# A change to a kernel

A Trainium2 kernel in Tile. Each change is traced through the code before it is run; then its result is given, and at the end why.

## The inputs

From the reference program:

~~~python
kernel_name = 'mk_flamingo_gated_d2_seqx_r2_a54e1a'
~~~

The reference program's inputs, by name, type and shape:

~~~text
x: float32 [8, 224, 512]
ctx_1024: float32 [8, 750, 512]
mask_BxSxS2_bf1: bool [8, 224, 750]
g_xattn: float32 [2]
g_ffn: float32 [2]
L0_xattn_Wq: float32 [512, 512]
L0_xattn_Wk: float32 [512, 512]
L0_xattn_Wv: float32 [512, 512]
L0_xattn_Wo: float32 [512, 512]
L0_ffn_w1: float32 [2048, 512]
L0_ffn_conv_w: float32 [2048, 1, 3]
L0_ffn_conv_b: float32 [2048]
L0_ffn_w2: float32 [512, 2048]
L1_xattn_Wq: float32 [512, 512]
L1_xattn_Wkv: float32 [512, 1024]
L1_xattn_Wo: float32 [512, 512]
L1_ffn_w_gate: float32 [1408, 512]
L1_ffn_w_up: float32 [1408, 512]
L1_ffn_w_down: float32 [512, 1408]
~~~

## The kernel

This version passes the check below. Parts that the changes do not touch are left out, as marked.

~~~python
from contextlib import ExitStack
import concourse.bass as bass
import concourse.tile as tile
from concourse import mybir
from concourse.masks import make_identity
F32 = mybir.dt.float32
BF16 = mybir.dt.bfloat16
U8 = mybir.dt.uint8
I32 = mybir.dt.int32
AF = mybir.ActivationFunctionType
ALU = mybir.AluOpType
AX = mybir.AxisListType
B, S, D = 8, 224, 512
M = 750
TP = 112
TF = 128
NF = B * S // TF
NT = S // TP
KC = D // 128
MH = M // 2
CP = 125
NKT = M // CP
HID0 = 2048
NC0 = HID0 // 128
HID1 = 1408
NC1 = HID1 // 128
CW = 352
QW = 704
BLK = 16
EPS = 1e-5
ROUND = 12582912.0
EXPONENT = 0x7F800000
STEP = 1.5 * 2.0**22
DOWN = 1.0 - 2.0**-23
MASKED = 3.0e38
class Net:
    def __init__(self, ctx, tc, t, out):
        self.ctx, self.tc, self.nc, self.t, self.out = ctx, tc, tc.nc, t, out
        self.flip = 0
    def pool(self, stack, name, bufs=1, side=None, space=None):
        kw = {}
        if side is not None:
            kw["side"] = side
        if space is not None:
            kw["space"] = space
        return stack.enter_context(self.tc.tile_pool(name=name, bufs=bufs, **kw))
    def ps(self, tag, shape, dtype=F32):
        pool, bufs = (self.psum, {"m": 2, "t": 1}[tag]) if tag in "mt" else self.core[tag]
        return pool.tile(shape, dtype, tag=tag, name=f"ps_{tag}", bufs=bufs)
    def psum_pool(self, stack, **tags):
        pool = self.pool(stack, "core", space=bass.MemoryType.PSUM)
        self.core = {tag: (pool, bufs) for tag, bufs in tags.items()}
    def evac(self, dst, src):
        self.flip ^= 1
        if self.flip:
            self.nc.scalar.copy(dst, src)
        else:
            self.nc.vector.tensor_copy(dst, src)
    def setup(self):
        nc, t = self.nc, self.t
        c = self.pool(self.ctx, "const", side="left")
        self.small = self.pool(self.ctx, "small", bufs=4, side="left")
        self.psum = self.pool(self.ctx, "psum", space=bass.MemoryType.PSUM)
        self.ident = c.tile([128, 128], F32, name="ident")
        make_identity(nc, self.ident)
        self.ident16 = c.tile([128, 128], BF16, name="ident16")
        nc.vector.tensor_copy(self.ident16, self.ident)
        self.pick = [c.tile([128, KC, CP], BF16, name=f"pick{n}") for n in range(2)]
        self.spread_r = c.tile([128, KC, 128], BF16, name="spread")
        for g in range(KC):
            for heads, pick in zip((16, 8), self.pick):
                one = c.tile([128, 1], F32, name="one", bufs=2)
                rows = self.ident.rearrange("p (h r) -> p h r", h=heads // KC)
                nc.vector.tensor_reduce(one, rows[:, :, 3 * g : 3 * g + 3], AX.XY, ALU.add)
                nc.vector.tensor_copy(pick[:, g, :], one.to_broadcast([128, CP]))
            own = c.tile([128, 2], F32, name="own", bufs=2)
            rows = self.ident.rearrange("p (h r) -> p h r", h=2)
            nc.vector.tensor_reduce(own, rows[:, :, 12 + 3 * g : 15 + 3 * g], AX.X, ALU.add)
            nc.vector.tensor_copy(
                self.spread_r[:, g, :].rearrange("p (h r) -> p h r", h=2),
                own.unsqueeze(2).to_broadcast([128, 2, 64]),
            )
        self.stat = [
            [c.tile([TP, NT, 128], BF16, name=f"stat{layer}_{n}") for n in range(2)]
# ... lines 85 to 88 left out
        self.ones = c.tile([128, 128], F32, name="ones")
        nc.gpsimd.memset(self.ones, 1.0)
        self.neghalf = c.tile([128, NT], F32, name="neghalf")
        nc.gpsimd.memset(self.neghalf, -0.5)
        graw = c.tile([128, 4], F32, name="graw")
        nc.sync.dma_start(out=graw, in_=t["gates"])
        self.gate = c.tile([128, 4], F32, name="gate")
        nc.scalar.activation(self.gate, graw, AF.Tanh)
        self.cw = c.tile([128, NC0, 3], F32, name="cw")
        self.cb = c.tile([128, NC0], F32, name="cb")
# ... lines 99 to 101 left out
        self.mid = [dram.tile([S, D], F32, name=f"mid{b}") for b in range(B)]
        self.last = dram.tile([B * S, D], F32, name="last")
        self.wd = dram.tile([128, NC1, D], F32, name="wd_quantized")
        self.xp = self.pool(self.ctx, "x", side="left")
    def load_x(self, src):
        x = self.xp.tile([TP, NT, D], F32, name="x", bufs=3)
        self.nc.sync.dma_start(out=x, in_=src.rearrange("(t p) d -> p t d", p=TP))
        return x
    def store_x(self, dst, x):
        self.nc.sync.dma_start(out=dst.rearrange("(t p) d -> p t d", p=TP), in_=x)
    def norm_stats(self, x):
        nc = self.nc
        mv = self.small.tile([TP, NT, 2], F32, name="mv")
        for i in range(NT):
            st = self.small.tile([TP, 6], F32, name="st")
            nc.vector.bn_stats(st, x[:, i, :])
            nc.vector.bn_aggr(mv[:, i, :], st)
        ve = self.small.tile([TP, NT], F32, name="ve")
        nc.vector.tensor_scalar(ve, mv[:, :, 1], EPS, None, ALU.add)
        rstd = self.small.tile([TP, NT], F32, name="rstd")
        nc.gpsimd.tensor_tensor(rstd, ve, self.neghalf[:TP], ALU.pow)
        return mv, rstd
    def normed(self, pool, x, i, mv, rstd):
        xn = pool.tile([TP, D], F32, name="xn")
        self.nc.vector.tensor_scalar(
            xn, x[:, i, :], mv[:, i, 0:1], rstd[:, i : i + 1], ALU.subtract, ALU.mult
        )
        return xn
    def transposed(self, dst, src, i):
        nc = self.nc
        half = src.dtype == BF16
        pt = self.ps("t", [128, KC, TP], BF16 if half else F32)
        ident = self.ident16 if half else self.ident
        for k in range(KC):
            nc.tensor.transpose(pt[:, k, :], src[:, k * 128 : (k + 1) * 128], ident[:TP, :TP])
        nc.scalar.copy(dst[:, :, i * TP : (i + 1) * TP], pt)
    def diagonals(self, cols):
        diags = []
        for col in cols:
            diags.append(self.small.tile([TP, TP], F32, name="diag", bufs=2))
            self.nc.vector.tensor_scalar(diags[-1], self.ident[:TP, :TP], col, None, ALU.mult)
        return diags
    def spread(self, dst, diags):
        nc = self.nc
        pb = self.ps("t", [128, S])
        for i, diag in enumerate(diags):
            nc.tensor.matmul(
                pb[:, i * TP : (i + 1) * TP], lhsT=self.ones[:TP, :], rhs=diag, start=True, stop=True
            )
        nc.scalar.copy(dst, pb)
    def pin(self):
        last = {}
        for ins in list(self.nc.cur_bb.bb.instructions):
            if ins.engine not in (
                mybir.EngineType.PE,
                mybir.EngineType.DVE,
                mybir.EngineType.Activation,
            ):
                continue
            if ins.engine in last:
                self.tc.add_manual_dep(
                    ins,
                    last[ins.engine].name,
                    mybir.DependencyInfo(
                        mybir.DependencyClass.NoSync, mybir.DependencyReason.DATA
                    ),
                    reason="traced order",
                )
            last[ins.engine] = ins
    def piece(self, queues):
# ... lines 172 to 182 left out
        return None
    def fill(self, us, *queues):
        while self.owed < us and self.piece(queues) is not None:
            pass
        self.owed = max(self.owed - us, 0)
    def pace(self, us, *queues):
        while self.behind < us and self.piece(queues) is not None:
            if self.apart:
                break
    def finish(self, queue):
        while self.piece([queue]) is not None:
            pass
        self.owed = 0
    def weight(self, name, ap):
        w = self.wpool.tile([128, KC, D], F32, name=name)
        self.nc.sync.dma_start(out=w, in_=ap.rearrange("(k p) e -> p k e", p=128))
        self.w[name] = w
    def load_ctx(self, n, c):
        ctx_b = self.t["ctx"][n % B].rearrange("(k p) m -> p k m", p=128)
        cx = self.att.tile([128, KC, MH], F32, name="cx", bufs=2)
        self.nc.sync.dma_start(out=cx, in_=ctx_b[:, :, c * MH : (c + 1) * MH])
        self.jobs.setdefault(n, {"b": n % B, "cx": []})["cx"].append(cx)
    def load_rest(self, n):
        b, job = n % B, self.jobs[n]
        job["x"] = self.load_x(self.t["x"][b] if n < B else self.mid[b])
        if n >= B:
            job["raw"] = self.load_masks(b)
    def keys(self, n, c, g):
        nc, job = self.nc, self.jobs[n]
        if "kT" not in job:
            job["kT"] = [
                self.att.tile([128, M], F32, name="kT", bufs=2 * KC) for _ in range(KC)
# ... lines 215 to 228 left out
    def queries(self, n):
        nc, pool, job = self.nc, self.att, self.jobs[n]
# ... lines 231 to 233 left out
        xnT = pool.tile([128, KC, S], F32, name="xnT")
# ... lines 235 to 239 left out
        qT = job["qT"] = pool.tile([128, KC, S], F32, name="qT", bufs=2)
        for g0 in range(0, KC, 2):
# ... lines 242 to 255 left out
    def keys_queries(self, n):
        q = self.queries(n)
        for c in range(2):
            for g in range(KC):
                yield from self.keys(n, c, g)
                if (c, g) in ((0, 0), (0, 1), (0, 3), (1, 0), (1, 1)):
                    yield next(q)
                if (c, g) == (1, 2):
                    yield from q
    def values(self, n):
        nc, job = self.nc, self.jobs[n]
        v = job["v"] = []
        for j in range(NKT):
            v.append(self.att.tile([CP, D], F32, name="v", bufs=NKT))
            c, at = divmod(j * CP, MH)
            pv = self.ps("m", [CP, D])
            for k in range(KC):
                nc.tensor.matmul(
                    pv,
                    lhsT=job["cx"][c][:, k, at : at + CP],
                    rhs=self.w["wv"][:, k, :],
                    start=k == 0,
                    stop=k == KC - 1,
                )
                if k < KC - 1:
                    yield 0.86, 0
            self.copy(v[j], pv)
            if n + 1 < 2 * B:
                if j % (NKT // 2) == NKT // 2 - 1:
                    self.load_ctx(n + 1, c)
                if j == NKT // 2 - 1:
                    self.load_rest(n + 1)
            yield 0.86, 0
    def project_out(self, n):
        nc, job = self.nc, self.jobs[n]
        x, aT = job["x"], job["aT"]
        for i in range(NT):
            po = self.ps("m", [TP, D])
            for g in range(KC):
                nc.tensor.matmul(
                    po,
                    lhsT=aT[:, g, i * TP : (i + 1) * TP],
                    rhs=self.w["wo"][:, g, :],
                    start=g == 0,
                    stop=g == KC - 1,
                )
                if g < KC - 1:
                    yield 0.86, 0
            xi = x[:, i, :]
            gcol = n // B
            nc.vector.scalar_tensor_tensor(
                xi, po, self.gate[:TP, gcol : gcol + 1], xi, ALU.mult, ALU.add
            )
            yield 0.86, 0.9
        if n >= B:
            b = job["b"]
            self.store_x(self.last[b * S : (b + 1) * S, :], x)
    def stat_rows(self, n, val):
        nc, pool = self.nc, self.att
        per, some = val.shape[2:]
        st = self.stat[n // B][n % 2]
        rows = st.rearrange("p t (h r) -> p t h r", h=per)[:, :, :, : 3 * some]
        rows = rows.rearrange("p t h (n c) -> p t h n c", c=3)
        left = val
        for part in range(3):
            piece = rows[:, :, :, :, part]
            nc.vector.tensor_copy(piece, left)
            if part < 2:
                rest = pool.tile([TP, NT, per, some], F32, name="rest", bufs=2)
# ... lines 325 to 327 left out
        def transposed():
            pt = self.ps("t", [128, NT, TP], BF16)
            for i in range(NT):
                nc.tensor.transpose(pt[:, i, :], st[:, i, :], self.ident16[:TP, :TP])
            sT = pool.tile([128, S], BF16, name="sT", bufs=2)
            nc.vector.tensor_copy(sT, pt.rearrange("p t q -> p (t q)"))
            return sT
        return transposed
    def weights_minus_max(self, heads, pick, sT, start):
        nc = self.nc
        for score, r, g, _, _ in heads:
            nc.tensor.matmul(
                score,
                lhsT=pick[r, g, :],
                rhs=sT[r, :].unsqueeze(1).to_broadcast([r.stop - r.start, 2, S]),
                start=start,
                stop=False,
            )
        for j in range(2):
            for score, r, _, q, k in heads:
                nc.tensor.matmul(
                    score[:, j * S : (j + 1) * S],
                    lhsT=k[r, j * CP : (j + 1) * CP],
                    rhs=q[r, :],
                    start=False,
                    stop=j == 1,
                )
    def attention16(self, n, early, late, beside):
        nc, pool, job = self.nc, self.att, self.jobs[n]
        kT, qT = job["kT"], job["qT"]
        rows = [slice(h * 32, (h + 1) * 32) for h in range(4)]
        part = pool.tile([TP, NT, KC, 4, 2], F32, name="part")
# ... lines 360 to 362 left out
                    sc = self.ps("quad", [TP, 4, 512])
# ... lines 364 to 380 left out
        val = pool.tile([TP, NT, KC, 4], F32, name="val")
# ... lines 382 to 391 left out
        sT = transposed()
        self.fill(0.7, late)
        self.behind = 0
        aT = job["aT"] = pool.tile([128, KC, S], F32, name="aT")
        for g in range(KC):
            pa = self.ps("pa", [128, 2, S])
            for j0 in range(0, NKT, 2):
                pw = self.ps("quad", [CP, 4, 512])
# ... lines 400 to 404 left out
                p = pool.tile([CP, 4, 2 * S], F32, name="p", bufs=2)
# ... lines 406 to 422 left out
            inv = pool.tile([128, 2, S], F32, name="inv")
# ... lines 424 to 427 left out
    def load_masks(self, b):
        nc, t = self.nc, self.t
        raws = []
        for i in range(NT):
            raws.append(self.att.tile([TP, M], U8, name="mraw", bufs=2))
            nc.sync.dma_start(out=raws[i], in_=t["mask"][b, i * TP : (i + 1) * TP, :])
        rawT = self.att.tile([CP, NKT, S], U8, name="mrawT")
        nc.sync.dma_start(out=rawT, in_=t["maskT"][b].rearrange("(j p) q -> p j q", p=CP))
        return raws, rawT
    def masks(self, raws, rawT):
        nc = self.nc
        masks = []
        for raw in raws:
            mb = self.att.tile([TP, 2, MH], BF16, name="mbias", bufs=2)
            nc.gpsimd.tensor_scalar(
                mb.rearrange("p c k -> p (c k)"), raw, -1.0, MASKED, ALU.add, ALU.mult
            )
            masks.append(mb)
        maskT = self.att.tile([CP, NKT, S], BF16, name="maskT")
        nc.gpsimd.tensor_scalar(maskT, rawT, -1.0, MASKED, ALU.add, ALU.mult)
        return masks, maskT
    def attention8(self, n, early, late, beside):
        self.copy = self.nc.vector.tensor_copy
        nc, pool, job = self.nc, self.att, self.jobs[n]
        kT, qT = job["kT"], job["qT"]
        rows = [slice(h * 64, (h + 1) * 64) for h in range(2)]
        masks, maskT = self.masks(*job["raw"])
        val = pool.tile([TP, NT, 2, 2, KC], F32, name="val8")
        total = pool.tile([TP, NT, 2, KC], F32, name="total")
        for g in range(KC):
            for i in range(NT):
                sc = self.ps("quad", [TP, 4, 512])
                for c in range(2):
                    for h, r in enumerate(rows):
                        nc.tensor.matmul(
                            sc[:, 2 * h + c, :MH],
                            lhsT=qT[r, g, i * TP : (i + 1) * TP],
                            rhs=kT[g][r, c * MH : (c + 1) * MH],
                            start=True,
                            stop=True,
                        )
                for h in range(2):
                    src = sc[:, 2 * h : 2 * h + 2, :MH]
                    mx = self.small.tile([TP, 1], F32, name="mx")
                    nc.vector.tensor_tensor_reduce(
                        out=src,
                        in0=src,
                        in1=masks[i],
                        scale=1.0,
                        scalar=-MASKED,
                        op0=ALU.add,
                        op1=ALU.max,
                        accum_out=mx,
                    )
                    nm = val[:, i, h, 0, g : g + 1]
                    nc.vector.tensor_scalar(nm, mx, -1.0e38, -1.0, ALU.max, ALU.mult)
                    nc.scalar.activation(
                        src, src, AF.Exp, bias=nm, accum_out=total[:, i, h, g : g + 1]
                    )
                self.fill(4.9, early, late)
                if g > 1 if n <= B + 1 else g < 2 and n == 2 * B - 1:
                    self.behind = 0
                    self.pace(0.1, beside)
        nc.vector.reciprocal(val[:, :, :, 1, :], total)
        transposed = self.stat_rows(n, val.rearrange("p t h w g -> p t h (w g)"))
        self.finish(early)
        self.copy = nc.scalar.copy
        self.fill(4.0, late)
        sT = transposed()
        self.fill(0.7, late)
        self.behind = -3.5 if n > B + 1 else 0
        aT = job["aT"] = pool.tile([128, KC, S], F32, name="aT")
        for g0 in range(0, KC, 2):
            heads = [(g, h, rows[h]) for g in (g0, g0 + 1) for h in range(2)]
            pi = self.ps("t", [128, 2, S])
            for g in range(g0, g0 + 2):
                nc.tensor.matmul(
                    pi[:, g - g0, :], lhsT=self.spread_r[:, g, :], rhs=sT, start=True, stop=True
                )
            inv = pool.tile([128, 2, S], F32, name="inv")
            nc.vector.tensor_copy(inv, pi)
            pa = self.ps("pa", [128, 2, S])
            for j0 in range(0, NKT, 2):
                pw = self.ps("quad", [CP, 4, 512])
                for at in range(4):
                    nc.tensor.matmul(
                        pw[:, at, : 2 * S],
                        lhsT=self.ident16[:CP, :CP],
                        rhs=maskT[:, j0 : j0 + 2, :],
                        start=True,
                        stop=False,
                    )
                self.weights_minus_max(
                    [
                        (pw[:, at, : 2 * S], r, g, qT[:, g, :], kT[g][:, j0 * CP : (j0 + 2) * CP])
                        for at, (g, h, r) in enumerate(heads)
                    ],
                    self.pick[1], sT, False,
                )
                p = pool.tile([CP, 4, 2 * S], F32, name="p", bufs=2)
                nc.scalar.activation(p, pw[:, :, : 2 * S], AF.Exp)
                if self.behind > 0:
                    self.behind = max(self.behind - 6.5, 0)
                if n < 2 * B - 1:
                    self.pace(3.0 if n == B else 1.0, beside)
                self.fill({B: 4.5, 2 * B - 1: 4.7}.get(n, 2.3), late)
                self.pace(6.0 if n == B else 1.0, beside)
                for j in (j0, j0 + 1):
                    for at, (g, h, r) in enumerate(heads):
                        col = g * 128 + h * 64
                        nc.tensor.matmul(
                            pa[r, g - g0, :],
                            lhsT=job["v"][j][:, col : col + 64],
                            rhs=p[:, at, (j - j0) * S : (j - j0 + 1) * S],
                            start=j == 0 and g == g0,
                            stop=j == NKT - 1 and g > g0,
                        )
            nc.vector.tensor_tensor(aT[:, g0 : g0 + 2, :], pa, inv, ALU.mult)
        self.finish(late)
    def ternary(self, stage, dst, src):
        nc = self.nc
        part = self.small.tile([128, 8], F32, name="part", bufs=2)
        pieces = []
        for i in range(8):
            pieces.append(stage.tile([128, HID0 // 2], F32, name="wst", bufs=8))
            nc.sync.dma_start(out=pieces[i], in_=src(i))
        for i in range(8):
            nc.vector.tensor_reduce(
                part[:, i : i + 1], pieces[i], AX.X, ALU.add, apply_absolute_value=True
            )
            yield 0, 1.2
        psum = self.ps("t", [128, 8])
        nc.tensor.matmul(psum, lhsT=self.ones, rhs=part, start=True, stop=True)
        tot = self.small.tile([128, 1], F32, name="wtot", bufs=2)
        nc.vector.tensor_reduce(tot, psum, AX.X, ALU.add)
        mean = stage.tile([128, 1], F32, name="wmean", bufs=2)
        nc.vector.tensor_scalar(mean, tot, 1.0 / (D * HID0), 1e-5, ALU.mult, ALU.max)
        inv = self.small.tile([128, 1], F32, name="winv", bufs=2)
        nc.vector.reciprocal(inv, mean)
        for i in range(8):
            ch = pieces[i]
            nc.vector.tensor_scalar(ch, ch, inv, 1.0, ALU.mult, ALU.min)
            nc.vector.tensor_scalar(ch, ch, -1.0, ROUND, ALU.max, ALU.add)
            nc.vector.tensor_scalar(dst(i), ch, ROUND, None, ALU.subtract)
            yield 0, 1.9
        return mean
    def ffn0_weights(self, pool, stage):
        t = self.t
        self.w1 = pool.tile([128, KC, HID0], BF16, name="w1")
        self.w2 = pool.tile([128, NC0, D], BF16, name="w2")
        w2 = self.w2.rearrange("p (i c) e -> p i (c e)", c=4)
        def piece(i):
            return i // 2, slice(i % 2 * (HID0 // 2), (i % 2 + 1) * (HID0 // 2))
        def at(m, i):
            r, cols = piece(i)
            return m[:, r, cols]
        def src(m, i):
            r, cols = piece(i)
            return t[m][r * 128 : (r + 1) * 128, cols]
# ... lines 587 to 589 left out
        self.worth1 = pool.tile([128, 1], F32, name="worth1")
        nc.vector.tensor_scalar(self.worth1, m1, 1.0 / 127.0, None, ALU.mult)
        self.worth2 = pool.tile([128, 1], F32, name="worth2")
# ... lines 593 to 595 left out
    def ffn0_setup(self, pool):
        self.hp = [pool.tile([128, 2, S + 2], F32, name=f"hp{i}") for i in range(2)]
        for h in self.hp:
            self.nc.gpsimd.memset(h, 0.0)
    def row_scales(self, most, least, worth):
        nc = self.nc
        mc = self.small.tile([TP, 1], F32, name="mc")
        nc.vector.tensor_scalar(mc, most, least, None, ALU.max)
        rc = self.small.tile([TP, 1], F32, name="rc")
        nc.vector.reciprocal(rc, mc)
        up = self.small.tile([TP, 1], F32, name="up")
        nc.vector.tensor_scalar(up, rc, 127.0, None, ALU.mult)
        down = self.small.tile([TP, 1], F32, name="down", bufs=6)
        nc.vector.tensor_tensor(down, mc, worth[:TP], ALU.mult)
        return up, down
    def ffn0(self, pool, n):
        nc, job = self.nc, self.jobs[n]
# ... lines 613 to 615 left out
        xqT = pool.tile([128, KC, S], BF16, name="xqT")
        downs, xqs = [], []
        for i in range(NT):
            xn = self.normed(pool, x, i, mv, rstd)
            most = self.small.tile([TP, 1], F32, name="most")
# ... lines 621 to 624 left out
            xqs.append(pool.tile([TP, D], BF16, name="xq", bufs=2))
# ... lines 626 to 632 left out
        bc = pool.tile([128, S], F32, name="bc")
# ... lines 634 to 636 left out
        hs = job["hs"] = pool.tile([128, NC0, S], F32, name="hs")
        mx = pool.tile([128, 2, S], F32, name="hmx")
        top = mx[:, 0, :]
        ys = {}
        def product(g):
# ... lines 642 to 654 left out
            y = ys[g] = pool.tile([128, 2, S], F32, name="y", bufs=3)
# ... lines 656 to 664 left out
        def taps(g):
            hp, y = self.hp[g % len(self.hp)], ys[g]
            for c in range(2):
                for tap, at in ((0, 0), (2, 2)):
                    nc.vector.scalar_tensor_tensor(
                        y[:, c, :],
                        hp[:, c, at : at + S],
                        self.cw[:, 2 * g + c, tap : tap + 1],
                        y[:, c, :],
                        ALU.mult,
                        ALU.add,
                    )
# ... lines 677 to 711 left out
        most = [self.small.tile([TP, 1], F32, name="most") for _ in range(NT)]
# ... lines 713 to 722 left out
        uc = pool.tile([128, S], F32, name="bc")
# ... lines 724 to 728 left out
        for c in range(0, NC0, 4):
# ... lines 730 to 733 left out
            nc.vector.tensor_scalar(
                hq[:, part, :S], hs[:, part, :], ROUND, -ROUND, ALU.add, ALU.add
            )
            yield 0, 1.7
    def ffn0_out(self, n, banks="t"):
        nc, job = self.nc, self.jobs[n]
        x, hq = job["x"], job["hq"]
        for i in range(NT):
            po = self.ps(banks[i % len(banks)], [TP, D])
            for c in range(NC0):
                nc.tensor.matmul(
                    po,
                    lhsT=hq[:, c, i * TP : (i + 1) * TP],
# ... lines 747 to 749 left out
                )
                if c % 4 == 3 and c < NC0 - 1:
                    yield 0.86, 0
            xi = x[:, i, :]
            nc.vector.scalar_tensor_tensor(xi, po, job["downs"][i], xi, ALU.mult, ALU.add)
            yield 0.86, 0.9
        self.store_x(self.mid[job["b"]], x)
    def fp4(self, pool, dst, src, n, bufs=1):
        nc = self.nc
        rows, nb = src.shape[0], n // BLK
        def new(name, width):
            most = D if n <= D else QW
            full = most * width // n
            return pool.tile([rows, full], F32, name=f"{name}{most}", bufs=bufs)[:, :width]
        def blocks(ap):
            return ap.rearrange("p (b k) -> p b k", k=BLK)
        def wide(ap):
            return ap.unsqueeze(2).to_broadcast([rows, nb, BLK])
        most, scale, inv = (new(f"q_{x}", nb) for x in ("most", "scale", "inv"))
        nc.vector.tensor_reduce(most, blocks(src), AX.X, ALU.max, apply_absolute_value=True)
        nc.vector.tensor_scalar(scale, most, 1.0 / 6.0, 1e-12, ALU.mult, ALU.max)
        nc.vector.reciprocal(inv, scale)
        a, e = new("q_a", n), new("q_e", n)
        nc.vector.scalar_tensor_tensor(
            blocks(a), blocks(src), DOWN, wide(inv), ALU.mult, ALU.mult
        )
        nc.vector.tensor_scalar(
            e.bitcast(I32), a.bitcast(I32), EXPONENT, None, ALU.bitwise_and
        )
        nc.vector.tensor_scalar(e, e, 1.0, STEP, ALU.max, ALU.mult)
        nc.vector.tensor_tensor(a, a, e, ALU.add)
        nc.vector.tensor_tensor(a, a, e, ALU.subtract)
        nc.gpsimd.tensor_tensor(blocks(dst), blocks(a), wide(scale), ALU.mult)
    def fp4_weights(self, work, puts):
        nc = self.nc
        pieces = [
            (put, src, r, c0, min(D, n_cols - c0))
            for put, src, n_rows, n_cols in puts
            for r in range(n_rows // 128)
            for c0 in range(0, n_cols, D)
        ]
        def load(n):
            _, src, r, c0, width = pieces[n]
            raw = work.tile([128, D], F32, name="wraw", bufs=2)[:, :width]
            nc.sync.dma_start(out=raw, in_=src[r * 128 : (r + 1) * 128, c0 : c0 + width])
            return raw
        def transposed(n, q):
            put, _, r, c0, width = pieces[n]
            nk = width // 128
            pt = self.ps("t", [128, nk, 128])
            for k in range(nk):
                nc.tensor.transpose(pt[:, k, :], q[:, k * 128 : (k + 1) * 128], self.ident)
            put(pt, c0 // 128, r)
        raw = load(0)
        for n in range(len(pieces)):
            ahead = load(n + 1) if n + 1 < len(pieces) else None
            q = work.tile([128, D], F32, name="wq4", bufs=2)[:, : pieces[n][-1]]
            self.fp4(work, q, raw, pieces[n][-1])
            yield 0, 4.0
            if n:
                transposed(n - 1, before)
                yield 0.45, 0
            raw, before = ahead, q
        transposed(len(pieces) - 1, q)
    def kept(self, dst):
        def put(pt, k, r):
            self.evac(dst[:, k : k + pt.shape[1], r * 128 : (r + 1) * 128], pt)
        return put
    def sent(self, work, dst):
        def put(pt, k, r):
            nk = pt.shape[1]
            some = work.tile([128, 4, 128], F32, name="wsome", bufs=2)
            self.evac(some[:, :nk, :], pt)
            self.nc.sync.dma_start(
                out=dst[:, k : k + nk, r * 128 : (r + 1) * 128], in_=some[:, :nk, :]
            )
        return put
    def ffn1_in(self, work, f, x, xn, xqT, bufs):
        nc = self.nc
        nc.sync.dma_start(out=x, in_=self.last[f * TF : (f + 1) * TF, :])
        st = self.small.tile([TF, 6], F32, name="st1")
        nc.vector.bn_stats(st, x)
        mv = self.small.tile([TF, 2], F32, name="mv1")
        nc.vector.bn_aggr(mv, st)
        ve = self.small.tile([TF, 1], F32, name="ve1")
        nc.vector.tensor_scalar(ve, mv[:, 1:2], EPS, None, ALU.add)
        rstd = self.small.tile([TF, 1], F32, name="rstd1")
        nc.gpsimd.tensor_tensor(rstd, ve, self.neghalf[:, 0:1], ALU.pow)
        yield 0, 1.2
        nc.vector.tensor_scalar(xn, x, mv[:, 0:1], rstd, ALU.subtract, ALU.mult)
        self.fp4(work, xn, xn, D, bufs)
        yield 0, 5.0
        pt = self.ps("t", [128, KC, TF])
        for k in range(KC):
            nc.tensor.transpose(pt[:, k, :], xn[:, k * 128 : (k + 1) * 128], self.ident)
        self.evac(xqT, pt)
        yield 0.45, 0
    def ffn1_hidden(self, xqT, h, gate, banks):
        nc = self.nc
        for c0 in range(0, HID1, CW):
            pg, pu = banks()
            for ps, wt in ((pg, self.wg), (pu, self.wu)):
                for k in range(KC):
                    nc.tensor.matmul(
                        ps[:, :CW],
                        lhsT=xqT[:, k, :],
                        rhs=wt[:, k, c0 : c0 + CW],
                        start=k == 0,
                        stop=k == KC - 1,
                    )
                    if ps is pg or k < KC - 1:
                        yield 0.6, 0
            th = gate()
            nc.scalar.activation(th, pg[:, :CW], AF.Tanh, scale=0.5)
            nc.vector.scalar_tensor_tensor(th, th, 1.0, pg[:, :CW], ALU.add, ALU.mult)
            nc.vector.scalar_tensor_tensor(
                h[:, c0 : c0 + CW], th, 0.5, pu[:, :CW], ALU.mult, ALU.mult
            )
            yield 0.6, 1.2
    def ffn1_out(self, pool, f, x, h, wd):
        nc = self.nc
        hqT = pool.tile([128, NC1, TF], F32, name="hqT", bufs=2)
        for k0 in range(0, NC1, 4):
            nk = min(4, NC1 - k0)
            pt = self.ps("th", [128, nk, TF])
            for k in range(k0, k0 + nk):
                nc.tensor.transpose(pt[:, k - k0, :], h[:, k * 128 : (k + 1) * 128], self.ident)
            self.evac(hqT[:, k0 : k0 + nk, :], pt)
        po = self.ps("m", [TF, D])
        for k in range(NC1):
            nc.tensor.matmul(
                po, lhsT=hqT[:, k, :], rhs=wd[:, k, :], start=k == 0, stop=k == NC1 - 1
            )
        y = pool.tile([TF, D], F32, name="yout", bufs=2)
        nc.vector.scalar_tensor_tensor(y, po, self.gate[:, 3:4], x, ALU.mult, ALU.add)
        nc.sync.dma_start(out=self.out[f * TF : (f + 1) * TF, :], in_=y)
    def ffn1_first(self, work):
        some = self.wpool.tile([128, KC, D], F32, name="wk")
        flat = self.wpool.tile([128, KC * D], F32, name="wq")
        self.head = {
            "x": [some[:, i, :] for i in range(3)],
            "xn": some[:, 3, :],
            "h": [flat[:, :HID1]],
            "xqT": flat[:, HID1 : HID1 + D].rearrange("p (k t) -> p k t", k=KC),
        }
        h = self.head
        yield from self.ffn1_in(work, 0, h["x"][0], h["xn"], h["xqT"], 1)
    def ffn1_head(self, work, beside):
        h = self.head
        flat = self.wpool.tile([128, KC * D], F32, name="wv")
        h["h"].append(flat[:, :HID1])
        def quantized(h):
            for c0 in range(0, HID1, D):
                part = h[:, c0 : min(c0 + D, HID1)]
                self.fp4(work, part, part, part.shape[1])
                yield 0, 4.0
        for f in range(2):
            ahead = self.ffn1_in(work, f + 1, h["x"][f + 1], h["xn"], h["xqT"], 1)
            for i, cost in enumerate(
                self.ffn1_hidden(
                    h["xqT"],
                    h["h"][f],
                    lambda: flat[:, HID1 : HID1 + CW],
                    lambda: [self.ps("m", [TF, CW]) for _ in range(2)],
                )
            ):
                yield cost
                if i % 8 == 7 and i < 16:
                    yield next(ahead)
            yield from ahead
            if f == 0:
                beside.append(quantized(h["h"][f]))
    def ffn1(self, pool, wd):
        def quantized(h):
            for c0 in range(0, HID1, QW):
                self.fp4(pool, h[:, c0 : c0 + QW], h[:, c0 : c0 + QW], QW, bufs=2)
        def banks():
            ps = self.ps("big", [TF, 2, 512])
            return ps[:, 0, :], ps[:, 1, :]
        x, h, xqT = self.head["x"], self.head["h"], self.head["xqT"]
        waiting = [(0, x[0], h[0]), (1, x[1], h[1])]
        x = x[2]
        quantized(h[1])
        for f in range(2, NF):
            h = pool.tile([TF, HID1], F32, name="h", bufs=3)
            for _ in self.ffn1_hidden(
                xqT, h, lambda: pool.tile([TF, CW], F32, name="gth", bufs=2), banks
            ):
                pass
            waiting.append((f, x, h))
            if f + 1 < NF:
                x = pool.tile([TF, D], F32, name="xf", bufs=5)
                xn = pool.tile([TF, D], F32, name="xn1", bufs=2)
                xqT = pool.tile([128, KC, TF], F32, name="xqT1", bufs=2)
                for _ in self.ffn1_in(pool, f + 1, x, xn, xqT, 2):
                    pass
            quantized(h)
            self.ffn1_out(pool, *waiting.pop(0), wd)
        for tile_ in waiting:
            self.ffn1_out(pool, *tile_, wd)
    def run(self):
        t = self.t
        self.setup()
        self.owed, self.behind, self.jobs, self.w = 0, 0, {}, {}
        self.copy = self.nc.scalar.copy
        right, w0 = ExitStack(), ExitStack()
        self.wpool = self.pool(self.ctx, "attw", side="right")
        self.att = self.pool(right, "att", side="right")
        self.psum_pool(right, quad=1, pa=1)
        w0pool = self.pool(w0, "ffn0w", side="left")
        stage_stack = ExitStack()
        sources = (
            {"wk": t["L0_Wk"], "wq": t["L0_Wq"], "wv": t["L0_Wv"], "wo": t["L0_Wo"]},
# ... lines 963 to 973 left out
        for name in ("wq", "wv", "wo"):
            self.weight(name, sources[0][name])
        beside = [self.ffn0_weights(w0pool, self.pool(stage_stack, "stage", side="left"))]
        self.finish([self.keys(0, 0, g) for g in range(KC)] + [self.queries(0), self.keys(0, 1, 0)])
        prep = ExitStack()
        def last_weights():
            w0.close()
            w1pool = self.pool(self.ctx, "ffn1w", side="left")
            self.wg = w1pool.tile([128, KC, HID1], F32, name="wg")
            self.wu = w1pool.tile([128, KC, HID1], F32, name="wu")
            self.ppool = self.pool(prep, "prep", side="left")
            yield from self.fp4_weights(
                self.ppool,
                (
                    (self.kept(self.wg), t["w_gate"], HID1, D),
                    (self.kept(self.wu), t["w_up"], HID1, D),
                    (self.sent(self.ppool, self.wd), t["w_down"], D, HID1),
                ),
            )
        for n in range(2 * B):
            early, late = [self.values(n)], []
            if n == 0:
                early = [self.keys(0, 1, g) for g in range(1, KC)] + early
            if n:
                early.insert(0, self.project_out(n - 1))
            if 2 <= n <= B:
                early.insert(0, self.ffn0_out(n - 2, ("t", "pa")))
            if n + 1 == B:
                self.weight("wk", sources[1]["wk"])
                self.weight("wq", sources[1]["wq"])
            if n == B:
                self.weight("wv", sources[1]["wv"])
            if n == 1:
                stage_stack.close()
                f0pool = self.pool(w0, "ffn0", side="left")
                self.ffn0_setup(f0pool)
            if 1 <= n <= B:
                beside.append(self.ffn0(f0pool, n - 1))
            if n == B:
                beside += [self.ffn0_out(B - 1), last_weights()]
            if n + 1 < 2 * B:
                late.append(self.keys_queries(n + 1))
            else:
                beside.insert(0, self.ffn1_first(self.ppool))
                late.append(self.ffn1_head(self.ppool, beside))
            (self.attention16 if n < B else self.attention8)(n, early, late, beside)
            if n == B:
                self.weight("wo", sources[1]["wo"])
            if n < B:
                self.finish(beside)
        self.finish(beside)
        self.finish([self.project_out(2 * B - 1)])
        self.pin()
        prep.close()
        right.close()
        with ExitStack() as last:
            self.psum_pool(last, big=2, th=1)
            wdpool = self.pool(last, "ffn1d", side="left")
            wd = wdpool.tile([128, NC1, D], F32, name="wd")
            self.nc.sync.dma_start(out=wd, in_=self.wd)
            self.ffn1(self.pool(last, "ffn1", side="right"), wd)
def kernel(
    x,
# ... lines 1037 to 1054 left out
):
# ... lines 1056 to 1058 left out
    def laid(a):
        return np.ascontiguousarray(a)
# ... lines 1061 to 1086 left out
    t = {
        name: nc.dram_tensor(
# ... lines 1089 to 1092 left out
    out = nc.dram_tensor("out_0", (B * S, D), F32, kind="ExternalOutput").ap()
# ... lines 1094 to 1098 left out
~~~

## The check

Each version is built for the chip and then run in the instruction-level simulator with its race detector on. The run must end, and the outputs must be finite and agree with the reference within bounds. A version can fail by a data race, a semaphore race, a deadlock, NaN or inf, wrong values, a read of memory that it has not written, or a refusal by the build. The simulator fills memory that was never written with NaN and refuses most reads of bytes that still belong to an earlier tile. Tile gives a tile its slot at its first write; tiles of one tag take their slots in the order in which the code first writes them, while other ready work may be reordered; a deadlock over slots is found when the kernel is built.

## Change 1, to the kernel above

~~~diff
--- before.py
+++ after.py
@@ -49,7 +49,7 @@
         return pool.tile(shape, dtype, tag=tag, name=f"ps_{tag}", bufs=bufs)
     def psum_pool(self, stack, **tags):
         pool = self.pool(stack, "core", space=bass.MemoryType.PSUM)
-        self.core = {tag: (pool, bufs) for tag, bufs in tags.items()}
+        self.core.update({tag: (pool, bufs) for tag, bufs in tags.items()})
     def evac(self, dst, src):
         self.flip ^= 1
         if self.flip:
@@ -61,6 +61,7 @@
         c = self.pool(self.ctx, "const", side="left")
         self.small = self.pool(self.ctx, "small", bufs=4, side="left")
         self.psum = self.pool(self.ctx, "psum", space=bass.MemoryType.PSUM)
+        self.core = {}
         self.ident = c.tile([128, 128], F32, name="ident")
         make_identity(nc, self.ident)
         self.ident16 = c.tile([128, 128], BF16, name="ident16")
@@ -456,18 +457,18 @@
         total = pool.tile([TP, NT, 2, KC], F32, name="total")
         for g in range(KC):
             for i in range(NT):
-                sc = self.ps("quad", [TP, 4, 512])
+                sc = [self.ps("half", [TP, 2, 512]) for _ in rows]
                 for c in range(2):
                     for h, r in enumerate(rows):
                         nc.tensor.matmul(
-                            sc[:, 2 * h + c, :MH],
+                            sc[h][:, c, :MH],
                             lhsT=qT[r, g, i * TP : (i + 1) * TP],
                             rhs=kT[g][r, c * MH : (c + 1) * MH],
                             start=True,
                             stop=True,
                         )
                 for h in range(2):
-                    src = sc[:, 2 * h : 2 * h + 2, :MH]
+                    src = sc[h][:, :, :MH]
                     mx = self.small.tile([TP, 1], F32, name="mx")
                     nc.vector.tensor_tensor_reduce(
                         out=src,
@@ -484,8 +485,8 @@
                     nc.scalar.activation(
                         src, src, AF.Exp, bias=nm, accum_out=total[:, i, h, g : g + 1]
                     )
-                self.fill(4.9, early, late)
-                if g > 1 if n <= B + 1 else g < 2 and n == 2 * B - 1:
+                self.fill(3.85, early, late)
+                if n > B + 1 or g > 1:
                     self.behind = 0
                     self.pace(0.1, beside)
         nc.vector.reciprocal(val[:, :, :, 1, :], total)
@@ -495,54 +496,64 @@
         self.fill(4.0, late)
         sT = transposed()
         self.fill(0.7, late)
-        self.behind = -3.5 if n > B + 1 else 0
+        self.behind = 0
         aT = job["aT"] = pool.tile([128, KC, S], F32, name="aT")
-        for g0 in range(0, KC, 2):
-            heads = [(g, h, rows[h]) for g in (g0, g0 + 1) for h in range(2)]
-            pi = self.ps("t", [128, 2, S])
-            for g in range(g0, g0 + 2):
-                nc.tensor.matmul(
-                    pi[:, g - g0, :], lhsT=self.spread_r[:, g, :], rhs=sT, start=True, stop=True
+        before = None
+        def values(g, j0, p, pa, inv):
+            for j in (j0, j0 + 1):
+                for h, r in enumerate(rows):
+                    col = g * 128 + h * 64
+                    nc.tensor.matmul(
+                        pa[r, g % 2, :],
+                        lhsT=job["v"][j][:, col : col + 64],
+                        rhs=p[:, h, (j - j0) * S : (j - j0 + 1) * S],
+                        start=j == 0,
+                        stop=j == NKT - 1,
+                    )
+            if g % 2 and j0 + 2 == NKT:
+                nc.vector.tensor_tensor(aT[:, g - 1 : g + 1, :], pa, inv, ALU.mult)
+        for g in range(KC):
+            if g % 2 == 0:
+                pi = self.ps("t", [128, 2, S])
+                for k in range(2):
+                    nc.tensor.matmul(
+                        pi[:, k, :], lhsT=self.spread_r[:, g + k, :], rhs=sT, start=True, stop=True
+                    )
+                invs = pool.tile([128, 2, S], F32, name="inv")
+                nc.vector.tensor_copy(invs, pi)
+            for j0 in range(0, NKT, 2):
+                pw = self.ps("half", [CP, 2, 512])
+                k = kT[g][:, j0 * CP : (j0 + 2) * CP]
+                self.weights_minus_max(
+                    [(pw[:, h, : 2 * S], r, g, qT[:, g, :], k) for h, r in enumerate(rows)],
+                    self.pick[1], sT, True,
                 )
-            inv = pool.tile([128, 2, S], F32, name="inv")
-            nc.vector.tensor_copy(inv, pi)
-            pa = self.ps("pa", [128, 2, S])
-            for j0 in range(0, NKT, 2):
-                pw = self.ps("quad", [CP, 4, 512])
-                for at in range(4):
-                    nc.tensor.matmul(
-                        pw[:, at, : 2 * S],
-                        lhsT=self.ident16[:CP, :CP],
-                        rhs=maskT[:, j0 : j0 + 2, :],
-                        start=True,
-                        stop=False,
-                    )
-                self.weights_minus_max(
-                    [
-                        (pw[:, at, : 2 * S], r, g, qT[:, g, :], kT[g][:, j0 * CP : (j0 + 2) * CP])
-                        for at, (g, h, r) in enumerate(heads)
-                    ],
-                    self.pick[1], sT, False,
+                both = pw[:, :, : 2 * S]
+                nc.vector.tensor_tensor(
+                    both.rearrange("p h (j q) -> p h j q", j=2),
+                    both.rearrange("p h (j q) -> p h j q", j=2),
+                    maskT[:, j0 : j0 + 2, :].unsqueeze(1).to_broadcast([CP, 2, 2, S]),
+                    ALU.add,
                 )
-                p = pool.tile([CP, 4, 2 * S], F32, name="p", bufs=2)
-                nc.scalar.activation(p, pw[:, :, : 2 * S], AF.Exp)
-                if self.behind > 0:
-                    self.behind = max(self.behind - 6.5, 0)
-                if n < 2 * B - 1:
-                    self.pace(3.0 if n == B else 1.0, beside)
-                self.fill({B: 4.5, 2 * B - 1: 4.7}.get(n, 2.3), late)
-                self.pace(6.0 if n == B else 1.0, beside)
-                for j in (j0, j0 + 1):
-                    for at, (g, h, r) in enumerate(heads):
-                        col = g * 128 + h * 64
-                        nc.tensor.matmul(
-                            pa[r, g - g0, :],
-                            lhsT=job["v"][j][:, col : col + 64],
-                            rhs=p[:, at, (j - j0) * S : (j - j0 + 1) * S],
-                            start=j == 0 and g == g0,
-                            stop=j == NKT - 1 and g > g0,
-                        )
-            nc.vector.tensor_tensor(aT[:, g0 : g0 + 2, :], pa, inv, ALU.mult)
+                p = pool.tile([CP, 4, 2 * S], F32, name="p", bufs=2)[:, :2, :]
+                nc.scalar.activation(p, both, AF.Exp)
+                if n <= B + 1:
+                    self.behind = max(self.behind - 3.2, 0)
+                    self.pace(1.5, beside)
+                elif n < 2 * B - 1:
+                    self.behind = 0
+                    self.pace(0.1, beside)
+                self.fill({B: 2.3, 2 * B - 1: 2.4}.get(n, 1.5), late)
+                if n == 2 * B - 1:
+                    self.behind = 0
+                    self.pace(0.1, beside)
+                if before is not None:
+                    values(*before)
+                if g % 2 == 0 and j0 == 0:
+                    pa, inv = self.ps("pa", [128, 2, S]), invs
+                before = g, j0, p, pa, inv
+        self.fill(2.0, late)
+        values(*before)
         self.finish(late)
     def ternary(self, stage, dst, src):
         nc = self.nc
@@ -754,7 +765,10 @@
             nc.vector.scalar_tensor_tensor(xi, po, job["downs"][i], xi, ALU.mult, ALU.add)
             yield 0.86, 0.9
         self.store_x(self.mid[job["b"]], x)
-    def fp4(self, pool, dst, src, n, bufs=1):
+    def fp4(self, *args):
+        for _ in self.fp4_steps(*args):
+            pass
+    def fp4_steps(self, pool, dst, src, n, bufs=1):
         nc = self.nc
         rows, nb = src.shape[0], n // BLK
         def new(name, width):
@@ -769,6 +783,7 @@
         nc.vector.tensor_reduce(most, blocks(src), AX.X, ALU.max, apply_absolute_value=True)
         nc.vector.tensor_scalar(scale, most, 1.0 / 6.0, 1e-12, ALU.mult, ALU.max)
         nc.vector.reciprocal(inv, scale)
+        yield 0, 1.0
         a, e = new("q_a", n), new("q_e", n)
         nc.vector.scalar_tensor_tensor(
             blocks(a), blocks(src), DOWN, wide(inv), ALU.mult, ALU.mult
@@ -776,10 +791,12 @@
         nc.vector.tensor_scalar(
             e.bitcast(I32), a.bitcast(I32), EXPONENT, None, ALU.bitwise_and
         )
+        yield 0, 1.1
         nc.vector.tensor_scalar(e, e, 1.0, STEP, ALU.max, ALU.mult)
         nc.vector.tensor_tensor(a, a, e, ALU.add)
         nc.vector.tensor_tensor(a, a, e, ALU.subtract)
         nc.gpsimd.tensor_tensor(blocks(dst), blocks(a), wide(scale), ALU.mult)
+        yield 0, 1.6
     def fp4_weights(self, work, puts):
         nc = self.nc
         pieces = [
@@ -804,8 +821,7 @@
         for n in range(len(pieces)):
             ahead = load(n + 1) if n + 1 < len(pieces) else None
             q = work.tile([128, D], F32, name="wq4", bufs=2)[:, : pieces[n][-1]]
-            self.fp4(work, q, raw, pieces[n][-1])
-            yield 0, 4.0
+            yield from self.fp4_steps(work, q, raw, pieces[n][-1])
             if n:
                 transposed(n - 1, before)
                 yield 0.45, 0
@@ -837,8 +853,8 @@
         nc.gpsimd.tensor_tensor(rstd, ve, self.neghalf[:, 0:1], ALU.pow)
         yield 0, 1.2
         nc.vector.tensor_scalar(xn, x, mv[:, 0:1], rstd, ALU.subtract, ALU.mult)
-        self.fp4(work, xn, xn, D, bufs)
-        yield 0, 5.0
+        yield 0, 0.6
+        yield from self.fp4_steps(work, xn, xn, D, bufs)
         pt = self.ps("t", [128, KC, TF])
         for k in range(KC):
             nc.tensor.transpose(pt[:, k, :], xn[:, k * 128 : (k + 1) * 128], self.ident)
@@ -901,8 +917,7 @@
         def quantized(h):
             for c0 in range(0, HID1, D):
                 part = h[:, c0 : min(c0 + D, HID1)]
-                self.fp4(work, part, part, part.shape[1])
-                yield 0, 4.0
+                yield from self.fp4_steps(work, part, part, part.shape[1])
         for f in range(2):
             ahead = self.ffn1_in(work, f + 1, h["x"][f + 1], h["xn"], h["xqT"], 1)
             for i, cost in enumerate(
@@ -914,7 +929,7 @@
                 )
             ):
                 yield cost
-                if i % 8 == 7 and i < 16:
+                if i % 5 == 2 and i < 25:
                     yield next(ahead)
             yield from ahead
             if f == 0:
@@ -922,7 +937,7 @@
     def ffn1(self, pool, wd):
         def quantized(h):
             for c0 in range(0, HID1, QW):
-                self.fp4(pool, h[:, c0 : c0 + QW], h[:, c0 : c0 + QW], QW, bufs=2)
+                self.fp4(pool, h[:, c0 : c0 + QW], h[:, c0 : c0 + QW], QW, 2)
         def banks():
             ps = self.ps("big", [TF, 2, 512])
             return ps[:, 0, :], ps[:, 1, :]
@@ -955,7 +970,9 @@
         right, w0 = ExitStack(), ExitStack()
         self.wpool = self.pool(self.ctx, "attw", side="right")
         self.att = self.pool(right, "att", side="right")
-        self.psum_pool(right, quad=1, pa=1)
+        self.psum_pool(right, pa=1)
+        banks = ExitStack()
+        self.psum_pool(banks, quad=1)
         w0pool = self.pool(w0, "ffn0w", side="left")
         stage_stack = ExitStack()
         sources = (
@@ -1003,6 +1020,8 @@
                 self.weight("wq", sources[1]["wq"])
             if n == B:
                 self.weight("wv", sources[1]["wv"])
+                banks.close()
+                self.psum_pool(banks, half=2)
             if n == 1:
                 stage_stack.close()
                 f0pool = self.pool(w0, "ffn0", side="left")
@@ -1025,6 +1044,7 @@
         self.finish([self.project_out(2 * B - 1)])
         self.pin()
         prep.close()
+        banks.close()
         right.close()
         with ExitStack() as last:
             self.psum_pool(last, big=2, th=1)
~~~

### Trace

1. The hunks in order.
- `psum_pool`: `self.core.update(...)`; `setup` starts `self.core = {}`.
- `attention8` scores: one 4-bank `quad` tile becomes two 2-bank `half` tiles, `sc[0]` and `sc[1]`; pacing numbers change.
- `attention8` weights: the loop runs per `g`; `half` tile `pw`; the mask is added by VectorE instead of an identity matmul; `p` keeps two of four heads' columns; the value matmuls move into `values(...)`, called one iteration late; `invs`, `pa` and `before` are new.
- `fp4` wraps `fp4_steps`, a generator with three yields; its callers are changed.
- `ffn1_head` advances `ahead` at `i % 5 == 2`.
- `run`: `quad` gets its own stack `banks`, closed at `n == B` and replaced by `half=2`; `banks.close()` precedes `right.close()`.

2. PSUM space: `m` 2 + `t` 1 + `pa` 1 + `quad` 4 = 8 banks before `n == B`. Afterwards `half=2` tiles of `[.., 2, 512]` F32 take 2 banks each, so 4, and the total is again 8. At the end `big=2` (4) + `th` 1 + `psum` 3 = 8. The pools nest: `pa` opens first, `banks` second, and `banks` closes before `right`. Does anything ask for `quad` after the close? The printed requests are in `attention16`, which runs only for `n < B`. That closes it as far as the printed lines show.

3. Score loop, g=0, i=0: `sc[0]` takes half slot 0 and `sc[1]` slot 1, first written in that order by the c=0 matmuls. The two row tiles (`r` 0-63 and 64-127) write different banks. At i=1 the new `sc[0]` waits for the earlier `sc[0]`, whose last accessor is the Exp with h=0, traced earlier. The last trip is the same. Sound.

4. Bits of `pw`. `weights_minus_max(..., True)` has its first matmul over `[125, 2, 224]` per head with `start=True`, one bank per head, then two `start=False` matmuls over columns 0-223 and 224-447. Both accumulate on bits set by the first. The Trainium skill's PSUM page says a `first_mm` matmul clears the whole bank on the written quadrants, and each head has its own bank, so neither head disturbs the other.

5. The VectorE add: output and in0 are `both` in PSUM, F32; in1 is `maskT` in SBUF, BF16, shape `[CP, 2, 2, S]` with a zero step over h. There is one PSUM input and a 4-byte PSUM output, both legal; three free dims are used. Values: 0 or about -3e38 added to a finite score stays inside F32. A masked entry whose row statistic is at its bound gives 1e38 - 3e38, finite. Exp gives 0.

6. `pa` flags: `start=j == 0` now holds for each g. Does the g=1 start lose g=0's sums in the same bank? With the delayed calls, g=0 runs j=0..5 completely before g=1 begins, so only bits are cleared and data stays. The next `pa` (g=2) is requested after `values(*before)` for g=1, j0=4, which traces the reader `nc.vector.tensor_tensor(aT[:, g - 1 : g + 1, :], pa, inv, ALU.mult)`. The one `pa` slot is therefore freed by an earlier traced instruction.

7. `p`, bufs=2, with the one-iteration delay. Iteration k writes `p` number k while number k-1 is still to be read; number k-2 was read by `values` in iteration k-1. Two slots are enough.

8. `inv` under the same delay. The tile is `invs = pool.tile([128, 2, S], F32, name="inv")` with no `bufs`. `pool` is `self.att`, made by `self.pool(right, "att", side="right")`, where `bufs=1` is the default. So there is one slot. Is the first tile's last read traced before the second tile's first write?
- g=0, j0=0: `invs` number 1 is written by `nc.vector.tensor_copy(invs, pi)`; later `pa, inv = ..., invs`, and `before` carries number 1.
- g=0 j0=2, 4 and g=1 j0=0, 2, 4: `inv` remains number 1. At the end of g=1, j0=4, `before = (1, 4, p, pa, inv1)`, and that `values` call has not been made.
- g=2, before the j0 loop: `pi` is made, two matmuls run, `invs` number 2 is requested, and `nc.vector.tensor_copy(invs, pi)` is traced as its first write.
- g=2, j0=0: the `pw` matmuls, the mask add and the Exp are traced, then `values(1, 4, p, pa, inv1)`, whose last line reads number 1 on VectorE.
So the write of number 2 comes first in the trace and the read of number 1 afterwards. The write needs the only slot, which is released only after all accessors of number 1, including that later multiply.

9. Could the scheduler move the copy behind the multiply? `pin` walks the instructions and, for PE, DVE and Activation, adds a NoSync dependency of each instruction on the previous one of its engine, reason "traced order". Both the copy and the multiply are `nc.vector`. The multiply therefore waits for the copy, and the copy waits for a release that waits for the multiply. The mask add between them is pinned too. `pin()` runs in `run` after every attention call, so all `attention8` calls are covered. Could the two tiles have different tags? Both come from the same statement, with the same variable and `name="inv"`, so they share one. The removed code traced the multiply at the end of each g0 turn, before the next `inv` was written, so this crossing is new.

10. Remaining places. `fp4_steps` contains yields, and `fp4` exhausts it, so direct callers still issue everything. `QW, 2` passes `bufs` positionally, as `*args` demands. `q` is complete before `transposed(n - 1, before)` a turn later.

11. Does `ffn1_head` at n=15 run before `ffn1_first` has written `xqT`? Early work is 32 pieces of 0.86, 27.5; fills of 3.85 reach past it only in the eighth trip, with seven paces before it, and `ffn1_first` has six yields. The body of `piece` is left out, so this stays a count on the printed costs. Likewise the end of `ffn0(7)` under the smaller pace at n=8 depends on left-out costs; no fault is drawn from it.

12. Weighing: PSUM bits, operands and values hold. The circular wait over the single `inv` slot arises at g=2 of the first `attention8`, n=8, on every schedule that obeys `pin`. No data is produced before it, since it is a cycle in the build's ordering. The forecast is a deadlock found when the kernel is built.

Verdict before the run: it deadlocks (chance of passing: 5 in 100).

### Result

The version deadlocked.

~~~text
DeadlockException: Deadlock detected!
Tile mrawT_8642 (needed by I-8643, InstDMACopy from kernel.py::436) is waiting for a slot of tag 'mrawT' (without tag= or offset=, a tile's tag is its name) of pool 'att' (bufs=1); all of that tag's slots are held by mrawT_7995.
Tile maskT_8526 (needed by I-8527, InstTensorScalarPtr from kernel.py::448) is waiting for a slot of tag 'maskT' (without tag= or offset=, a tile's tag is its name) of pool 'att' (bufs=1); all of that tag's slots are held by maskT_7788.
Tile x_8636 (needed by I-8637, InstDMACopy from kernel.py::109) is waiting for a slot of tag 'x' (without tag= or offset=, a tile's tag is its name) of pool 'x' (bufs=3); all of that tag's slots are held by x_5990, x_6958, x_7989.
Tile mbias_9183 (needed by I-9184, InstTensorScalarPtr from kernel.py::443) is waiting for a slot of tag 'mbias' (without tag= or offset=, a tile's tag is its name) of pool 'att' (bufs=2); all of that tag's slots are held by mbias_8522, mbias_8524.
Tile mraw_9326 (needed by I-9327, InstDMACopy from kernel.py::434) is waiting for a slot of tag 'mraw' (without tag= or offset=, a tile's tag is its name) of pool 'att' (bufs=2); all of that tag's slots are held by mraw_8638, mraw_8640.
Tile cx_8634 (needed by I-8635, InstDMACopy from kernel.py::204) is waiting for a slot of tag 'cx' (without tag= or offset=, a tile's tag is its name) of pool 'att' (bufs=2); all of that tag's slots are held by cx_7987, cx_8073.
Tile inv_8306 (needed by I-8307, InstTensorCopy from kernel.py::523) is waiting for a slot of tag 'inv' (without tag= or offset=, a tile's tag is its name) of pool 'att' (bufs=1); all of that tag's slots are held by inv_8111.
Tile ps_t_8319 (needed by I-8320, InstMatmult from kernel.py::657) is waiting for a slot of tag 't' of pool 'psum' (bufs=1); all of that tag's slots are held by ps_t_8303.
If the tiles on a line above must be live at the same time, raise bufs= for their tag or give some of them another tag.
[cut]
~~~

## Trying a fix

Steps 8 and 9 found this fault: inv_8306, first written by the InstTensorCopy at line 523, waits for the one slot held by inv_8111. A repair needs room for both pairs. The same slip sits in fp4_steps, whose q_scale and q_inv stay open across yields while quantized and ahead share ppool.

~~~diff
--- before.py
+++ after.py
@@ -63,4 +63,5 @@
         self.psum = self.pool(self.ctx, "psum", space=bass.MemoryType.PSUM)
         self.core = {}
+        self.open = ()
         self.ident = c.tile([128, 128], F32, name="ident")
         make_identity(nc, self.ident)
@@ -520,5 +521,5 @@
                         pi[:, k, :], lhsT=self.spread_r[:, g + k, :], rhs=sT, start=True, stop=True
                     )
-                invs = pool.tile([128, 2, S], F32, name="inv")
+                invs = aT[:, g : g + 2, :]
                 nc.vector.tensor_copy(invs, pi)
             for j0 in range(0, NKT, 2):
@@ -769,5 +770,11 @@
         for _ in self.fp4_steps(*args):
             pass
-    def fp4_steps(self, pool, dst, src, n, bufs=1):
+    def fp4_steps(self, *args):
+        for _ in self.open:
+            pass
+        mine = self.open = self.fp4_parts(*args)
+        for _ in range(3):
+            yield next(mine, (0, 0))
+    def fp4_parts(self, pool, dst, src, n, bufs=1):
         nc = self.nc
         rows, nb = src.shape[0], n // BLK
~~~

Each pair's reciprocals now lie in their own columns of aT until the multiply overwrites them in place, so the copy waits for no later read and no space is added. project_out of the previous job is traced before, by finish(early). A new fp4 call first ends the suspended one, and three yields per call keep the pacing count. The left-out piece body and tag t, held across yields by ffn0_out, remain the risk. Chance of passing: 77 in 100.

The patched version passed the check.

The run confirms that the patched version builds and computes rightly in the check; it was not run on a chip. Keeping the reciprocals in `aT` cures the fault for the check and retains the one-turn delay. "A repair needs room for both pairs" is too strong: tracing the second pair's `pi` matmuls and copy after the multiply would also remove this cycle. No run tested the `fp4_steps` guard alone or showed that its overlap occurs; where it acts, it gives up paced interleaving.

## Why change 1 failed

The rule that decides the case: a tile's first write waits for every access to the tile whose slot it takes, so in a tag with one slot no such access may be ordered behind that write, as an access traced later on the same pinned engine is. The single slot comes from the `bufs=1` default of `pool`, the order from `pin`. Before the change each `g0` turn ended with its multiply, ahead of the next copy.

On a chip. The build stops while the instructions are being ordered, so no program exists and nothing reaches a chip.

The trace in hindsight. The forecast was right, and steps 8 and 9 decided it.

One detail is false: step 1 calls `pa` new, although the removed loop already had `pa = self.ps("pa", [128, 2, S])`; nothing later rests on it. The recounts hold: 8 banks before and after n=8; 32 early pieces, 27.52 in cost; six yields in `ffn1_first`.

Step 2 rests partly on left-out lines outside `attention16`, such as those of `keys`, `queries` and `ffn0`, and step 11 on `piece`. The passing run shows that neither place fails in the patched version. Step 10 did not ask whether generators suspended inside `fp4_steps` share the `bufs=1` tiles of `ppool`. The patched version guards that place, so whether it would have failed without the guard stays open.

To carry over. When a consumer is delayed by one loop turn, check for every single-slot tile it reads, not only the double-buffered ones, that the next tile of that tag is first written after the delayed read in traced order, above all where the engine's order is pinned.
